# First convolution: float32r high/low split products with a double-buffered splitting pipeline across ScalarE, VectorE and TensorE

A Trainium2 kernel in raw Bass, reviewed for correctness before it was run.

## The reference

~~~python
import numpy as np
import jax
import jax.numpy as jnp
def _softmax(x, axis=-1):
    return jax.nn.softmax(x, axis=axis)
def _gelu(x):
    return jax.nn.gelu(x, approximate=True)
def _silu(x):
    return jax.nn.silu(x)
def _sigmoid(x):
    return jax.nn.sigmoid(x)
def _layernorm(x, axis=-1, eps=1e-05):
    m = jnp.mean(x, axis=axis, keepdims=True)
    v = jnp.var(x, axis=axis, keepdims=True)
    return (x - m) / jnp.sqrt(v + eps)
def _scatter_add(tgt, idx, src, axis=0):
    return tgt.at[idx].add(src)
def _segment_sum(src, seg, n):
    return jax.ops.segment_sum(src, seg, n)
kernel_name = 'mk_metaformer_d2_conv_nchw512_r4_e0ccdc'
def setup_inputs(seed: int=0):
    np.random.seed(seed)
    _w = jnp.asarray
    def _rec_inputs():
        import jax
        import jax.numpy as jnp
        _gk = jax.random.key(seed)
        x = -0.0001329 + 0.9999 * jax.random.normal(jax.random.fold_in(_gk, 1), (16, 128, 24, 24), jnp.float32)
        return x
    x = _rec_inputs()
    def _L0_conv_setup():
        import jax, jax.numpy as jnp
        import numpy as np
        from jax import lax
        DW_HASH_CH = 1337
        DW_HASH_KH = 7919
        DW_HASH_KW = 2971
        DW_HASH_LAYER = 104729
        SIGN_HASH_A = 4099
        SIGN_HASH_B = 6151
        SIGN_HASH_C = 14887
        CHANNELS = 128
        KH, KW = (7, 7)
        CODEBOOK_SIZE = 1024
        LAYER_ID = 3
        STRIDE = (1, 1)
        PADDING = ((3, 3), (3, 3))
        def _hash_tables():
            ch = np.arange(CHANNELS).reshape(CHANNELS, 1, 1)
            kh = np.arange(KH).reshape(1, KH, 1)
            kw = np.arange(KW).reshape(1, 1, KW)
            idx = (ch * DW_HASH_CH + kh * DW_HASH_KH + kw * DW_HASH_KW + LAYER_ID * DW_HASH_LAYER) % CODEBOOK_SIZE
            bits = (ch * SIGN_HASH_A + kh * SIGN_HASH_B + kw * SIGN_HASH_C + LAYER_ID * (SIGN_HASH_A + 29)) % 2
            signs = bits.astype(np.float32) * 2.0 - 1.0
            return (jnp.asarray(idx), jnp.asarray(signs))
        _IDX, _SIGNS = _hash_tables()
        key = jax.random.key(seed)
        k1, k2 = jax.random.split(key)
        x = jax.random.normal(k1, (16, CHANNELS, 24, 24), dtype=jnp.float32)
        codebook = jax.random.normal(k2, (CODEBOOK_SIZE,), dtype=jnp.float32) * 0.01
        bias = jnp.zeros((CHANNELS,), dtype=jnp.float32)
        return {'x': x, 'codebook': codebook, 'bias': bias}
    _L0_conv_all = _L0_conv_setup()
    _L0_conv_in = {k: v for k, v in _L0_conv_all.items() if k in ('codebook', 'bias')}
    del _L0_conv_all
    def _L0_ffn_setup():
        import jax, jax.numpy as jnp
        import numpy as np
        D_MODEL = 128
        D_FF = 512
        NUM_EXPERTS = 8
        TOP_K = 2
        key = jax.random.key(seed)
        k_x, k_g, k_w1, k_w2 = jax.random.split(key, 4)
        x = jax.random.normal(k_x, (8, 1024, D_MODEL), dtype=jnp.float32)
        Wg = jax.random.normal(k_g, (D_MODEL, NUM_EXPERTS), dtype=jnp.float32) * (1.0 / np.sqrt(D_MODEL))
        W1 = jax.random.normal(k_w1, (NUM_EXPERTS, D_MODEL, D_FF), dtype=jnp.float32) * (1.0 / np.sqrt(D_MODEL))
        W2 = jax.random.normal(k_w2, (NUM_EXPERTS, D_FF, D_MODEL), dtype=jnp.float32) * (1.0 / np.sqrt(D_FF))
        return {'x': x, 'Wg': Wg, 'W1': W1, 'W2': W2}
    _L0_ffn_all = _L0_ffn_setup()
    _L0_ffn_in = {k: v for k, v in _L0_ffn_all.items() if k in ('Wg', 'W1', 'W2')}
    del _L0_ffn_all
    def _L1_conv_setup():
        import jax, jax.numpy as jnp
        from jax import lax
        import numpy as np
        UP = 2
        DOWN = 2
        PADDING = (11, 10, 11, 10)
        GAIN = float(np.sqrt(2.0))
        SLOPE = 0.2
        CLAMP = 256.0
        UP_TAPS = 12
        IN_CUTOFF = 8.0
        OUT_CUTOFF = 8.0
        IN_HALF_WIDTH = 6.0
        OUT_HALF_WIDTH = 6.0
        TEMP_FS = 32.0
        def _design_lowpass(numtaps, cutoff, width, fs):
            nyq = fs / 2.0
            atten = 2.285 * (numtaps - 1) * np.pi * (width / nyq) + 7.95
            if atten > 50.0:
                beta = 0.1102 * (atten - 8.7)
            elif atten > 21.0:
                beta = 0.5842 * (atten - 21.0) ** 0.4 + 0.07886 * (atten - 21.0)
            else:
                beta = 0.0
            m = np.arange(numtaps) - (numtaps - 1) / 2.0
            c = cutoff / nyq
            h = c * np.sinc(c * m)
            h = h * np.kaiser(numtaps, beta)
            h = h / np.sum(h)
            return h.astype(np.float32)
        def _upfirdn2d_sep(x, f, up, down, pad, gain):
            N, C, H, W = x.shape
            fr = f[::-1].astype(x.dtype)
            kH = fr.reshape(1, 1, -1, 1)
            kW = fr.reshape(1, 1, 1, -1)
            px0, px1, py0, py1 = pad
            xr = x.reshape(N * C, 1, H, W)
            xr = lax.conv_general_dilated(xr, kH, window_strides=(down, 1), padding=((py0, py1 + up - 1), (0, 0)), lhs_dilation=(up, 1))
            xr = lax.conv_general_dilated(xr, kW, window_strides=(1, down), padding=((0, 0), (px0, px1 + up - 1)), lhs_dilation=(1, up))
            Ho, Wo = (xr.shape[2], xr.shape[3])
            return xr.reshape(N, C, Ho, Wo) * gain
        key = jax.random.key(seed)
        k1, k2 = jax.random.split(key)
        x = jax.random.normal(k1, (8, 128, 16, 16), dtype=jnp.float32)
        bias = jax.random.normal(k2, (128,), dtype=jnp.float32) * 0.1
        up_filter = jnp.asarray(_design_lowpass(UP_TAPS, IN_CUTOFF, IN_HALF_WIDTH * 2, TEMP_FS))
        down_filter = jnp.asarray(_design_lowpass(UP_TAPS, OUT_CUTOFF, OUT_HALF_WIDTH * 2, TEMP_FS))
        return {'x': x, 'bias': bias, 'up_filter': up_filter, 'down_filter': down_filter}
    _L1_conv_all = _L1_conv_setup()
    _L1_conv_in = {k: v for k, v in _L1_conv_all.items() if k in ('bias', 'up_filter', 'down_filter')}
    del _L1_conv_all
    def _L1_ffn_setup():
        import jax, jax.numpy as jnp
        import numpy as np
        TOP_K = 2
        key = jax.random.key(seed)
        k0, k1, k2, k3, k4 = jax.random.split(key, 5)
        B, S, D, F, E = (1, 512, 128, 256, 8)
        scale = 0.02
        hidden_states = jax.random.normal(k0, (B, S, D), dtype=jnp.float32)
        router_w = jax.random.normal(k1, (D, E), dtype=jnp.float32) * scale
        w1 = jax.random.normal(k2, (E, D, F), dtype=jnp.float32) * scale
        w2 = jax.random.normal(k3, (E, F, D), dtype=jnp.float32) * scale
        w3 = jax.random.normal(k4, (E, D, F), dtype=jnp.float32) * scale
        return {'hidden_states': hidden_states, 'router_w': router_w, 'w1': w1, 'w2': w2, 'w3': w3}
    _L1_ffn_all = _L1_ffn_setup()
    _L1_ffn_in = {k: v for k, v in _L1_ffn_all.items() if k in ('router_w', 'w1', 'w2', 'w3')}
    del _L1_ffn_all
    return {'x': x, 'L0_conv_codebook': _L0_conv_in['codebook'], 'L0_conv_bias': _L0_conv_in['bias'], 'L0_ffn_Wg': _L0_ffn_in['Wg'], 'L0_ffn_W1': _L0_ffn_in['W1'], 'L0_ffn_W2': _L0_ffn_in['W2'], 'L1_conv_bias': _L1_conv_in['bias'], 'L1_conv_up_filter': _L1_conv_in['up_filter'], 'L1_conv_down_filter': _L1_conv_in['down_filter'], 'L1_ffn_router_w': _L1_ffn_in['router_w'], 'L1_ffn_w1': _L1_ffn_in['w1'], 'L1_ffn_w2': _L1_ffn_in['w2'], 'L1_ffn_w3': _L1_ffn_in['w3']}
def reference(x, L0_conv_codebook, L0_conv_bias, L0_ffn_Wg, L0_ffn_W1, L0_ffn_W2, L1_conv_bias, L1_conv_up_filter, L1_conv_down_filter, L1_ffn_router_w, L1_ffn_w1, L1_ffn_w2, L1_ffn_w3):
    import jax
    import jax.numpy as jnp
    def _L0_conv_ref(x, codebook, bias):
        import jax, jax.numpy as jnp
        import numpy as np
        from jax import lax
        DW_HASH_CH = 1337
        DW_HASH_KH = 7919
        DW_HASH_KW = 2971
        DW_HASH_LAYER = 104729
        SIGN_HASH_A = 4099
        SIGN_HASH_B = 6151
        SIGN_HASH_C = 14887
        CHANNELS = 128
        KH, KW = (7, 7)
        CODEBOOK_SIZE = 1024
        LAYER_ID = 3
        STRIDE = (1, 1)
        PADDING = ((3, 3), (3, 3))
        def _hash_tables():
            ch = np.arange(CHANNELS).reshape(CHANNELS, 1, 1)
            kh = np.arange(KH).reshape(1, KH, 1)
            kw = np.arange(KW).reshape(1, 1, KW)
            idx = (ch * DW_HASH_CH + kh * DW_HASH_KH + kw * DW_HASH_KW + LAYER_ID * DW_HASH_LAYER) % CODEBOOK_SIZE
            bits = (ch * SIGN_HASH_A + kh * SIGN_HASH_B + kw * SIGN_HASH_C + LAYER_ID * (SIGN_HASH_A + 29)) % 2
            signs = bits.astype(np.float32) * 2.0 - 1.0
            return (jnp.asarray(idx), jnp.asarray(signs))
        _IDX, _SIGNS = _hash_tables()
        weight = codebook[_IDX] * _SIGNS.astype(codebook.dtype)
        weight = weight[:, None, :, :]
        out = lax.conv_general_dilated(x, weight, window_strides=STRIDE, padding=PADDING, dimension_numbers=('NCHW', 'OIHW', 'NCHW'), feature_group_count=CHANNELS)
        return out + bias[None, :, None, None]
    def _L0_ffn_ref(x, Wg, W1, W2):
        import jax, jax.numpy as jnp
        import numpy as np
        D_MODEL = 128
        D_FF = 512
        NUM_EXPERTS = 8
        TOP_K = 2
        B, S, D = x.shape
        E = Wg.shape[-1]
        router_logits = jnp.einsum('bsd,de->bse', x, Wg)
        top_logits, top_idx = jax.lax.top_k(router_logits, TOP_K)
        top_w = jax.nn.softmax(top_logits, axis=-1)
        combine = jnp.sum(jax.nn.one_hot(top_idx, E, dtype=x.dtype) * top_w[..., None], axis=-2)
        xt = x.reshape(B * S, D)
        cw = combine.reshape(B * S, E)
        out = jnp.zeros_like(xt)
        for e in range(E):
            h = jax.nn.silu(xt @ W1[e]) @ W2[e]
            out = out + cw[:, e:e + 1] * h
        return out.reshape(B, S, D)
    def _L1_conv_ref(x, bias, up_filter, down_filter):
        import jax, jax.numpy as jnp
        from jax import lax
        import numpy as np
        UP = 2
        DOWN = 2
        PADDING = (11, 10, 11, 10)
        GAIN = float(np.sqrt(2.0))
        SLOPE = 0.2
        CLAMP = 256.0
        UP_TAPS = 12
        IN_CUTOFF = 8.0
        OUT_CUTOFF = 8.0
        IN_HALF_WIDTH = 6.0
        OUT_HALF_WIDTH = 6.0
        TEMP_FS = 32.0
        def _design_lowpass(numtaps, cutoff, width, fs):
            nyq = fs / 2.0
            atten = 2.285 * (numtaps - 1) * np.pi * (width / nyq) + 7.95
            if atten > 50.0:
                beta = 0.1102 * (atten - 8.7)
            elif atten > 21.0:
                beta = 0.5842 * (atten - 21.0) ** 0.4 + 0.07886 * (atten - 21.0)
            else:
                beta = 0.0
            m = np.arange(numtaps) - (numtaps - 1) / 2.0
            c = cutoff / nyq
            h = c * np.sinc(c * m)
            h = h * np.kaiser(numtaps, beta)
            h = h / np.sum(h)
            return h.astype(np.float32)
        def _upfirdn2d_sep(x, f, up, down, pad, gain):
            N, C, H, W = x.shape
            fr = f[::-1].astype(x.dtype)
            kH = fr.reshape(1, 1, -1, 1)
            kW = fr.reshape(1, 1, 1, -1)
            px0, px1, py0, py1 = pad
            xr = x.reshape(N * C, 1, H, W)
            xr = lax.conv_general_dilated(xr, kH, window_strides=(down, 1), padding=((py0, py1 + up - 1), (0, 0)), lhs_dilation=(up, 1))
            xr = lax.conv_general_dilated(xr, kW, window_strides=(1, down), padding=((0, 0), (px0, px1 + up - 1)), lhs_dilation=(1, up))
            Ho, Wo = (xr.shape[2], xr.shape[3])
            return xr.reshape(N, C, Ho, Wo) * gain
        y = _upfirdn2d_sep(x, up_filter, UP, 1, PADDING, float(UP * UP))
        y = y + bias[None, :, None, None]
        y = jnp.where(y >= 0, y, y * SLOPE) * GAIN
        y = jnp.clip(y, -CLAMP, CLAMP)
        y = _upfirdn2d_sep(y, down_filter, 1, DOWN, (0, 0, 0, 0), 1.0)
        return y
    def _L1_ffn_ref(hidden_states, router_w, w1, w2, w3):
        import jax, jax.numpy as jnp
        import numpy as np
        TOP_K = 2
        B, S, D = hidden_states.shape
        E = router_w.shape[1]
        x = hidden_states.reshape(-1, D)
        T = x.shape[0]
        router_logits = x @ router_w
        probs = jax.nn.softmax(router_logits.astype(jnp.float32), axis=-1)
        routing_weights, selected_experts = jax.lax.top_k(probs, TOP_K)
        routing_weights = routing_weights / routing_weights.sum(axis=-1, keepdims=True)
        routing_weights = routing_weights.astype(x.dtype)
        combine = jnp.zeros((T, E), dtype=x.dtype).at[jnp.arange(T)[:, None], selected_experts].add(routing_weights)
        gate = jax.nn.silu(jnp.einsum('td,edf->tef', x, w1))
        up = jnp.einsum('td,edf->tef', x, w3)
        h = gate * up * combine[:, :, None]
        out = jnp.einsum('tef,efd->td', h, w2)
        return out.reshape(B, S, D)
    def _gn(v, G=32, eps=1e-05):
        B_, C_, H_, W_ = v.shape
        g = v.reshape(B_, G, C_ // G, H_, W_)
        m = jnp.mean(g, axis=(2, 3, 4), keepdims=True)
        s = jnp.var(g, axis=(2, 3, 4), keepdims=True)
        return ((g - m) / jnp.sqrt(s + eps)).reshape(v.shape)
    def _ln_c(v, eps=1e-06):
        m = jnp.mean(v, axis=1, keepdims=True)
        s = jnp.var(v, axis=1, keepdims=True)
        return (v - m) / jnp.sqrt(s + eps)
    def _ln_t(v, eps=1e-05):
        m = jnp.mean(v, axis=-1, keepdims=True)
        s = jnp.var(v, axis=-1, keepdims=True)
        return (v - m) / jnp.sqrt(s + eps)
    def _to_tokens(v):
        B_, C_, H_, W_ = v.shape
        return v.reshape(B_, C_, H_ * W_).transpose(0, 2, 1)
    def _from_tokens(t, like):
        B_, C_, H_, W_ = like.shape
        return t.transpose(0, 2, 1).reshape(B_, C_, H_, W_)
    x = x + _L0_conv_ref(_ln_c(x), L0_conv_codebook, L0_conv_bias)
    t = _to_tokens(x)
    t = t + _L0_ffn_ref(_ln_t(t), L0_ffn_Wg, L0_ffn_W1, L0_ffn_W2)
    x = _from_tokens(t, x)
    x = x + _L1_conv_ref(_ln_c(x), L1_conv_bias, L1_conv_up_filter, L1_conv_down_filter)
    t = _to_tokens(x)
    t = t + _L1_ffn_ref(_ln_t(t), L1_ffn_router_w, L1_ffn_w1, L1_ffn_w2, L1_ffn_w3)
    x = _from_tokens(t, x)
    return x
_drawn_inputs = setup_inputs
def setup_inputs(seed=0):
    import zlib
    import numpy as np
    out = dict(_drawn_inputs(seed))
    spreads = {'L0_conv_bias': (0.0, 0.1)}
    factors = {'L1_ffn_router_w': 8.0, 'L1_ffn_w1': 8.0, 'L1_ffn_w2': 8.0, 'L1_ffn_w3': 8.0}
    for name, (base, spread) in spreads.items():
        noise = np.random.default_rng([zlib.crc32(name.encode()), seed]).standard_normal(out[name].shape)
        drawn = base * np.exp(spread * noise) if base else spread * noise
        out[name] = jnp.asarray(drawn.astype(out[name].dtype))
    for name, factor in factors.items():
        out[name] = (out[name] * factor).astype(out[name].dtype)
    return out
~~~

## The kernel before

This version passed the check below.

Parts that the change does not touch are left out, as marked.

~~~python
from contextlib import ExitStack, contextmanager
import numpy as np
import concourse.bass as bass
from concourse import mybir
F32 = mybir.dt.float32
F32R = mybir.dt.float32r
BF16 = mybir.dt.bfloat16
I32 = mybir.dt.int32
U32 = mybir.dt.uint32
ALU = mybir.AluOpType
ACT = mybir.ActivationFunctionType
AX = mybir.AxisListType
P = 128
IMAGES, SIDE = 16, 24
PIXELS = SIDE * SIDE
TOKENS = IMAGES * PIXELS
TILES = TOKENS // P
EXPERTS = 8
FF = 512
BLOCKS = 2 * TILES + EXPERTS
TABLE = BLOCKS + 8
REGION = TOKENS + P
SPARE = TABLE - 2 * TILES
PAY = 132
DEST, WEIGHT = P, P + 1
NORM_STEPS, PICK_STEPS, PLACE_STEPS = 3, 6, 4
CGS, CIN, RPAD = 4, 32, 32
TAPS, HALO = 7, 3
WPAD = SIDE + 2 * HALO
NW = IMAGES * SIDE
KLEN = TAPS * P
WRING = 4
ROWS = 5
TPX = ROWS * SIDE
QT = 5
IG = 4
IMAGE_GROUPS = IMAGES // IG
GROUPS = IMAGE_GROUPS * QT
NC = IG * P
CHOICES = 2 * IG
ANSWERS = GROUPS * TPX * CHOICES
FIR = 12
UP = 58
PAIRS = UP // 2
PPX = 2 * UP
N_UP = 2 * ROWS + 4
N_DOWN = 2 * ROWS
GAIN = float(np.sqrt(2.0))
@contextmanager
def stage_semaphores(nc, prefix):
    taken = []
    def named(name):
        taken.append(nc.alloc_semaphore(name=prefix + name))
        return taken[-1]
    yield named
    nc.clear_and_free_semaphores(taken)
    nc.all_engine_barrier()
def pixels(q):
    return (ROWS if q < QT - 1 else SIDE - ROWS * (QT - 1)) * SIDE
def tile_of(dram, ig, q):
    v = dram.rearrange("(n p) c -> p n c", p=PIXELS)
    return v[q * TPX:q * TPX + pixels(q), bass.ds(ig * IG, IG), :]
def need(eng, sem, value, beat=None):
    if isinstance(value, int) and value <= 0:
        return
    eng.wait_ge(sem, value)
    if beat is not None:
        eng.sem_inc(beat, 1)
def last_user(n, ring, turn):
    return n - ring if n >= ring else max(m for m in range(turn) if m % ring == n) - turn
def groups(eng, step, between=None):
    for q in range(QT):
        step(0, q)
    if between is not None:
        between()
    with eng.Fori(1, IMAGE_GROUPS) as ig:
        for q in range(QT):
            step(ig, q)
def before(ig, q):
    if q:
        return ig, q - 1
    return None if isinstance(ig, int) and ig == 0 else (ig - 1, QT - 1)
class Chain:
    def __init__(self, eng, sem, base=0):
        self.eng, self.sem, self.base, self.n = eng, sem, base, 0
    def after(self, ins, beat=None):
        ins.then_inc(self.sem, 1)
        self.n += 1
        need(self.eng, self.sem, self.base + self.n, beat)
def conv0_phase(nc, io, x1d):
    with ExitStack() as ctx:
        sb = lambda n, s, d=F32: ctx.enter_context(nc.sbuf_tensor(n, s, d))
        sem = ctx.enter_context(stage_semaphores(nc, ""))
        x = sb("c0_x", [P, NW, CIN])
        pad = sb("c0_pad", [P, CIN, IMAGES, WPAD])
        sq = sb("c0_sq", [P, NW, CIN])
        part = sb("c0_part", [P, NW])
        rstd = sb("c0_rstd", [P, NW])
        wring = sb("c0_w", [P, WRING, KLEN])
        tmp = sb("c0_tmp", [P, 2, NW])
        bias = sb("c0_bias", [P, CIN])
        mean_w = sb("c0_meanw", [P, P])
        check = sb("c0_check", [P, 2, NW])
        osign = sb("c0_osign", [P, 2])
        ps_stat = [ctx.enter_context(nc.psum_tensor(f"c0_ps{i}", [P, 512], F32)) for i in range(4)]
        ps = [ctx.enter_context(nc.psum_tensor(f"c0_acc{i}", [P, 512], F32)) for i in range(4)]
        mean_w_in = sem("c0_mean_w_in")
        consts_in, x_in = sem("c0_consts_in"), [sem(f"c0_x_in{i}") for i in range(4)]
        w_in = [sem(f"c0_w_in{i}") for i in range(WRING)]
        padded, sums, mean_ready, centred = sem("c0_padded"), sem("c0_sums"), sem("c0_mean"), sem("c0_centred")
        var_summed, var_ready, std_ready = sem("c0_var_summed"), sem("c0_var_ready"), sem("c0_std_ready")
        squared, chain, rstd_ready, normed = sem("c0_squared"), sem("c0_chain"), sem("c0_rstd_ready"), sem("c0_normed")
        acc_ready, acc_free, x1_ready, stored = sem("c0_acc_ready"), sem("c0_acc_free"), sem("c0_x1_ready"), sem("c0_stored")
        Q = NW // 4
        PER_STORE = 8
        block = ctx.enter_context(nc.Block())
        def store(eng, cg):
            eng.wait_ge(x1_ready, CIN)
            for n in range(0, IMAGES, PER_STORE):
                eng.dma_start(
                    x1d[:, n * SIDE:(n + PER_STORE) * SIDE, cg * CIN:(cg + 1) * CIN],
                    x[cg * RPAD:cg * RPAD + SIDE, n * SIDE:(n + PER_STORE) * SIDE, :]).then_inc(stored, 16)
        def normalise(vector, n):
            v = pad[:, :, n, HALO:HALO + SIDE]
            return vector.tensor_tensor(v, v, rstd[:, n * SIDE:(n + 1) * SIDE].unsqueeze(1).to_broadcast([P, CIN, SIDE]), ALU.mult)
        @block.sync
        def _(sp):
            for q in range(4):
                sp.dma_start(x[:, q * Q:(q + 1) * Q, :], io["xh"][:, q * Q:(q + 1) * Q, :]).then_inc(x_in[q], 16)
            with sp.Fori(0, CIN // WRING) as it:
                for s in range(WRING):
                    sp.wait_ge(acc_free, WRING * it + s + 1)
                    sp.dma_start(wring[:, s, :], io["w0"][bass.ds(WRING * it + s, 1)].rearrange("a p k -> p (a k)")
                                 ).then_inc(w_in[s], 16)
            store(sp, 0)
            store(sp, 1)
            sp.wait_ge(stored, 16 * IMAGES // PER_STORE * CGS)
        @block.gpsimd
        def _(pool):
            nc.gpsimd.memset(pad[:, :, :, 0:HALO], 0.0).then_inc(padded, 1)
            nc.gpsimd.memset(pad[:, :, :, HALO + SIDE:], 0.0).then_inc(padded, 1)
            for q in range(4):
                pool.wait_ge(rstd_ready, q + 1)
                normalise(nc.gpsimd, 4 * q + 3).then_inc(normed, 1)
        @block.scalar
        def _(act):
            act.dma_start(mean_w[:], io["mean_w"]).then_inc(mean_w_in, 16)
            act.wait_ge(x_in[1], 16)
            for dst, name in ((bias[:], "bias0"), (check[:], "check"), (osign[:], "osign")):
                act.dma_start(dst, io[name]).then_inc(consts_in, 16)
            for q in range(4):
                act.wait_ge(centred, q + 1)
                src = pad[:, :, 4 * q:4 * q + 4, HALO:HALO + SIDE].rearrange("p c n w -> p n w c")
                for k in range(4):
                    ins = nc.scalar.activation(sq[:, q * Q + k * SIDE:q * Q + (k + 1) * SIDE, :], src[:, k], ACT.Square)
                ins.then_inc(squared, 1)
            for q in range(4):
                act.wait_ge(var_ready, q + 1)
                cols = slice(q * Q, (q + 1) * Q)
                nc.scalar.activation(rstd[:, cols], rstd[:, cols], ACT.Sqrt).then_inc(std_ready, 1)
            store(act, 2)
            store(act, 3)
        @block.tensor
        def _(pe):
            pe.wait_ge(mean_w_in, 16)
            def mean(q):
                pe.wait_ge(sums, q + 1)
                nc.tensor.matmul(ps_stat[q][:, 0:Q], mean_w[:], part[:, q * Q:(q + 1) * Q], start=True, stop=True
                                 ).then_inc(mean_ready, 1)
            def variance(q):
                pe.wait_ge(squared, q + 1)
                for c in range(CIN):
                    ins = nc.tensor.matmul(ps_stat[q][:, 0:Q], mean_w[:], sq[:, q * Q:(q + 1) * Q, c], start=c == 0, stop=c == CIN - 1)
                ins.then_inc(var_summed, 1)
            mean(0)
            mean(1)
            for q in range(4):
                if q < 2:
                    mean(q + 2)
                variance(q)
            pe.wait_ge(normed, 8)
            pe.wait_ge(padded, 2)
            with pe.Fori(0, CIN // WRING) as it:
                for s in range(WRING):
                    pe.wait_ge(w_in[s], 16 * it + 16)
                    pe.wait_ge(acc_free, WRING * it + s + 1)
                    for kw in range(TAPS):
                        ins = nc.tensor.matmul(ps[s][:, 0:NW], wring[:, s, kw * P:(kw + 1) * P],
                                               pad[:, bass.ds(WRING * it + s, 1), :, kw:kw + SIDE].rearrange("p a n w -> p (a n) w"),
                                               start=kw == 0, stop=kw == TAPS - 1)
                    ins.then_inc(acc_ready, 1)
        @block.vector
        def _(dve):
            dve.sem_inc(acc_free, WRING)
            ch = Chain(dve, chain)
            def add_up(q):
                cols = slice(q * Q, (q + 1) * Q)
                dve.wait_ge(x_in[q], 16)
                nc.vector.tensor_reduce(part[:, cols], x[:, cols, :], AX.X, ALU.add).then_inc(sums, 1)
            def centre(q):
                dve.wait_ge(mean_ready, q + 1)
                for k in range(4):
                    c = slice(q * Q + k * SIDE, q * Q + (k + 1) * SIDE)
                    ins = nc.vector.tensor_tensor(
                        pad[:, :, 4 * q + k, HALO:HALO + SIDE].rearrange("p c w -> p w c"), x[:, c, :],
                        ps_stat[q][:, k * SIDE:(k + 1) * SIDE].unsqueeze(2).to_broadcast([P, SIDE, CIN]), ALU.subtract)
                ins.then_inc(centred, 1)
            add_up(0)
            for q in range(4):
                if q < 3:
                    add_up(q + 1)
                centre(q)
            dve.wait_ge(consts_in, 48)
            for q in range(4):
                cols = slice(q * Q, (q + 1) * Q)
                dve.wait_ge(var_summed, q + 1)
                nc.vector.tensor_scalar(rstd[:, cols], ps_stat[q][:, 0:Q], 1e-6, None, ALU.add).then_inc(var_ready, 1)
                dve.wait_ge(std_ready, q + 1)
                ch.after(nc.vector.reciprocal(rstd[:, cols], rstd[:, cols]))
                ch.after(nc.vector.tensor_tensor(rstd[:, cols], rstd[:, cols], check[:, 0, cols], ALU.mult))
                dve.sem_inc(rstd_ready, 1)
                for k in range(3):
                    ins = normalise(nc.vector, 4 * q + k)
                ins.then_inc(normed, 1)
            base = ch.n
            with dve.Fori(0, CIN // WRING) as it:
                step = Chain(dve, chain, base + 2 * WRING * it)
                for s in range(WRING):
                    dve.wait_ge(acc_ready, WRING * it + s + 1)
                    ins = nc.vector.scalar_tensor_tensor(tmp[:, s % 2, :], ps[s][:, 0:NW], osign[:, s % 2:s % 2 + 1], check[:, 1, :],
                                                         ALU.mult, ALU.mult)
                    step.after(ins)
                    dve.sem_inc(acc_free, 1)
                    xr = x[:, :, bass.ds(WRING * it + s, 1)].rearrange("p n a -> p (n a)")
                    step.after(nc.vector.scalar_tensor_tensor(xr, tmp[:, s % 2, :], bias[:, bass.ds(WRING * it + s, 1)], xr,
                                                              ALU.add, ALU.add))
                    dve.sem_inc(x1_ready, 1)
class Routing:
    def __init__(self, nc, ctx):
        sb = lambda n, s, d=F32: ctx.enter_context(nc.sbuf_tensor(n, s, d))
        self.x = sb("x", [P, GROUPS, IG, P])
        self.ident = sb("ident", [P, P])
        self.before = sb("before", [P, P], BF16)
        self.ones = sb("ones", [P, P], BF16)
        self.blank = sb("blank", [P, EXPERTS, PAY])
        self.iota8 = sb("iota8", [P, CHOICES, EXPERTS])
        self.region = sb("region", [P, IG * EXPERTS])
        self.block_no = sb("block_no", [1, TABLE])
        self.dest = sb("dest", [P, GROUPS, CHOICES], I32)
        self.wg = sb("wg", [P, 2, EXPERTS])
        self.table = sb("table", [1, 2, TABLE], I32)
        self.gh = sb("gh", [P, N_UP * PPX], F32R)
        self.gl = sb("gl", [P, N_UP * PPX], F32R)
        self.down = sb("down", [P, N_DOWN * TPX])
class ExpertWeights:
    def __init__(self, nc, ctx, layer):
        sb = lambda n, d=F32: ctx.enter_context(nc.sbuf_tensor(f"{n}_{layer}", [P, EXPERTS * FF], d))
        self.w1h, self.w1l, self.w2 = sb("w1h", F32R), sb("w1l", F32R), sb("w2")
        self.w1f = self.w1l[:].bitcast(F32)
def weights_load(wt, eng, io, layer, w_in):
    k2 = FF // P if layer == 0 else FF // P // 2
    eng.dma_start(wt.w1f, io[f"w1_{layer}"].rearrange("p e f -> p (e f)")).then_inc(w_in, 16)
    eng.dma_start(wt.w2[:].rearrange("p (e k) -> p e k", e=EXPERTS)[:, :, 0:k2 * P],
                  io[f"w2_{layer}"].rearrange("p e c d -> p e (c d)")).then_inc(w_in, 16)
class Norm:
    def __init__(self, nc, ctx, sem, name, eps):
        sb = lambda n, s: ctx.enter_context(nc.sbuf_tensor(f"{name}_{n}", s, F32))
        self.nc, self.eps = nc, eps
        self.stats, self.mv = sb("stats", [P, IG, 6]), sb("mv", [P, IG, 2])
        self.rstd = sb("rstd", [P, IG])
        self.chain, self.beat = sem(f"{name}_chain"), sem(f"{name}_beat")
        self.var_ready, self.std_ready, self.applied = (sem(f"{name}_{n}") for n in ("var", "std", "applied"))
def norm_measure(m, dve, ig, q, x):
    nc, px, g = m.nc, pixels(q), QT * ig + q
    ch = Chain(dve, m.chain, NORM_STEPS * g)
    for t in range(IG):
        ins = nc.vector.bn_stats(m.stats[0:px, t, :], x[:, t, :])
    ch.after(ins, m.beat)
    for t in range(IG):
        ins = nc.vector.bn_aggr(m.mv[0:px, t, :], m.stats[0:px, t, :])
    ch.after(ins)
    nc.vector.tensor_scalar(m.rstd[0:px], m.mv[0:px, :, 1], m.eps, None, ALU.add).then_inc(m.var_ready, 1)
def norm_root(m, act, ig, q):
    px = pixels(q)
# ... lines 285 to 291 left out
def norm_apply(m, dve, ig, q, out, x):
    px = pixels(q)
    for t in range(IG):
        ins = m.nc.vector.tensor_scalar(out[:, t, :], x[:, t, :], m.mv[0:px, t, 0:1], m.rstd[0:px, t:t + 1],
                                           ALU.subtract, ALU.mult)
    ins.then_inc(m.applied, 1)
class Router:
    def __init__(self, nc, ctx, sem, r, layer, xs):
        sb = lambda n, s, d=F32: ctx.enter_context(nc.sbuf_tensor(f"r{layer}_{n}", s, d))
        ps = lambda n: ctx.enter_context(nc.psum_tensor(f"r{layer}_ps_{n}", [P, 512], F32))
# ... lines 302 to 315 left out
        self.t_e, self.t_prev, self.t_j, self.t_f = (sb(f"tab{i}", [1, TABLE]) for i in range(4))
        self.ps_t, self.ps_l, self.ps_rank = ps("t"), ps("l"), ps("rank")
        self.scattered = [sem(f"scattered{q}") for q in range(QT)]
        (self.chain, self.pool_beat, self.xn_ready, self.turned, self.xnt_ready, self.logits_ready,
# ... lines 320 to 326 left out
def route_normalise(ro, dve, ig, q):
    px = pixels(q)
    if isinstance(ig, int) and ig == 0 and q == 0:
        dve.wait_ge(ro.cleared, 2)
    need(dve, ro.scattered[q], 16 * CHOICES * ig)
    ro.nc.vector.tensor_copy(
        ro.xn[0:px, q, :, :, DEST].bitcast(I32),
        ro.r.dest[0:px, bass.ds(QT * ig + q, 1), :].rearrange("p a (t k) -> p k (a t)", k=2))
    norm_apply(ro.norm, dve, ig, q, ro.xn[0:px, q, 0, :, 0:P],
                    ro.r.x[0:px, bass.ds(QT * ig + q, 1)].rearrange("p a t c -> p (a t) c"))
def route_copy_rows(ro, act, ig, q):
    px = pixels(q)
    need(act, ro.norm.applied, QT * ig + q + 1)
    ro.nc.scalar.activation(ro.xn[0:px, q, 1, :, 0:P], ro.xn[0:px, q, 0, :, 0:P], ACT.Copy).then_inc(ro.xn_ready, 1)
def route_turn(ro, pe, ig, q):
    px, g = pixels(q), QT * ig + q
    need(pe, ro.norm.applied, g + 1)
    need(pe, ro.xnt_ready, g)
    for t in range(IG):
        ins = ro.nc.tensor.transpose(ro.ps_t[:, t * P:t * P + px], ro.xn[0:px, q, 0, t, 0:P], ro.r.ident[0:px, 0:px])
    ins.then_inc(ro.turned, 1)
def route_copy_turned(ro, act, ig, q):
    px, g = pixels(q), QT * ig + q
    need(act, ro.turned, g + 1)
    need(act, ro.logits_ready, g)
    ro.nc.scalar.activation(ro.xnt[:, :, 0:px], ro.ps_t[:].rearrange("p (t x) -> p t x", x=P)[:, :, 0:px], ACT.Copy
                              ).then_inc(ro.xnt_ready, 1)
def route_logits(ro, pe, ig, q):
# ... lines 355 to 357 left out
    for t in range(IG):
        ins = ro.nc.tensor.matmul(ro.ps_l[0:px, t * EXPERTS:(t + 1) * EXPERTS], ro.xnt[:, t, 0:px],
                                    ro.r.wg[:, ro.layer, :], start=True, stop=True)
    ins.then_inc(ro.logits_ready, 1)
def route_pick(ro, dve, ig, q):
# ... lines 363 to 369 left out
    for t in range(IG):
        ins = nc.vector.max_index(ro.top_at[0:px, t, :], ro.top[0:px, t, :], cols(t))
    nc.vector.tensor_tensor(ro.gap[0:px], ro.top[0:px, :, 1], ro.top[0:px, :, 0], ALU.subtract).then_inc(ro.gap_ready, 1)
    ch.after(ins)
    ch.after(nc.vector.tensor_copy(ro.at[0:px].rearrange("p (t k) -> p t k", k=2), ro.top_at[0:px, :, 0:2]))
    ch.after(nc.vector.tensor_tensor(ro.onehot[0:px].rearrange("p t k e -> p (t k) e"), ro.r.iota8[0:px],
                                     ro.at[0:px].unsqueeze(2).to_broadcast([px, CHOICES, EXPERTS]), ALU.is_equal))
    ch.after(nc.vector.tensor_tensor(ro.picked[0:px], ro.onehot[0:px, :, 0, :], ro.onehot[0:px, :, 1, :], ALU.add))
    dve.sem_inc(ro.picked_ready, 1)
    nc.vector.tensor_reduce(ro.group_sum[0:px], ro.picked[0:px].rearrange("p t e -> p e t"), AX.X, ALU.add
                            ).then_inc(ro.chain, 1)
def route_exponent(ro, act, ig, q):
# ... lines 382 to 384 left out
def route_ranks(ro, pe, ig, q):
    nc, px, g = ro.nc, pixels(q), QT * ig + q
    need(pe, ro.picked_ready, g + 1)
    out = lambda t: ro.ps_rank[0:px, t * EXPERTS:IG * EXPERTS]
    nc.tensor.matmul(out(0), ro.r.before[0:px, 0:px], ro.picked[0:px].rearrange("p t e -> p (t e)"), start=True, stop=False)
    for t in range(IG - 1):
        nc.tensor.matmul(out(t + 1), ro.r.ones[0:px, 0:px],
                         ro.picked[0:px, t, :].unsqueeze(1).to_broadcast([px, IG - 1 - t, EXPERTS]), start=False, stop=False)
    nc.tensor.matmul(out(0), ro.r.ones[:, 0:px], ro.earlier[:].unsqueeze(1).to_broadcast([P, IG, EXPERTS]),
                     start=False, stop=True).then_inc(ro.rank_ready, 1)
def route_place(ro, dve, ig, q):
    nc, px, g = ro.nc, pixels(q), QT * ig + q
    ch = Chain(dve, ro.chain, (PICK_STEPS + PLACE_STEPS) * g + PICK_STEPS)
    need(dve, ro.exp_ready, g + 1)
    nc.vector.tensor_scalar(ro.den[0:px], ro.ex[0:px], 1.0, None, ALU.add)
    need(dve, ro.rank_ready, g + 1)
    need(dve, ro.chain, ch.base)
    nc.vector.tensor_tensor(ro.earlier[0:px], ro.earlier[0:px], ro.group_sum[0:px], ALU.add)
    ch.after(nc.vector.tensor_tensor(ro.rank[0:px], ro.ps_rank[0:px, 0:IG * EXPERTS], ro.r.region[0:px], ALU.add))
    nc.vector.reciprocal(ro.xn[0:px, q, 0, :, WEIGHT], ro.den[0:px])
    rank = ro.rank[0:px].rearrange("p (t e) -> p t e", e=EXPERTS).unsqueeze(2).to_broadcast([px, IG, 2, EXPERTS])
    ch.after(nc.vector.tensor_tensor(ro.prod[0:px], ro.onehot[0:px], rank, ALU.mult))
    nc.vector.tensor_tensor(ro.xn[0:px, q, 1, :, WEIGHT], ro.ex[0:px], ro.xn[0:px, q, 0, :, WEIGHT], ALU.mult)
    ch.after(nc.vector.tensor_reduce(ro.slot_f[0:px], ro.prod[0:px].rearrange("p t k e -> p (t k) e"), AX.X, ALU.add))
    need(dve, ro.scattered[q], 16 * CHOICES * ig)
    ch.after(nc.vector.tensor_copy(ro.slot[0:px, q], ro.slot_f[0:px]))
    dve.sem_inc(ro.slot_ready, 1)
def route_scatter(ro, pool, ig, q):
    px, g = pixels(q), QT * ig + q
    need(pool, ro.xn_ready, g + 1, ro.pool_beat)
    need(pool, ro.slot_ready, g + 1, ro.pool_beat)
    for t in range(IG):
        for k in range(2):
            c = 2 * t + k
            ro.nc.gpsimd.indirect_dma_start(ro.xs, bass.IndirectOffsetOnAxis(ap=ro.slot[0:px, q, c:c + 1], axis=0),
                                              ro.xn[0:px, q, k, t, :], None).then_inc(ro.scattered[q], 16)
def route_count_all(ro, pe):
    pe.wait_ge(ro.chain, (PICK_STEPS + PLACE_STEPS) * GROUPS)
    ro.nc.tensor.matmul(ro.ps_rank[:, 0:EXPERTS], ro.r.ones[:], ro.earlier[:], start=True, stop=True
                          ).then_inc(ro.counted, 1)
def route_make_table(ro, dve):
# ... lines 426 to 428 left out
    ch.after(nc.vector.tensor_copy(ro.count[:], ro.ps_rank[:, 0:EXPERTS]))
    nc.vector.tensor_tensor(ro.tail_i[:], ro.count[0:1], r.region[0:1, 0:EXPERTS], ALU.add).then_inc(ro.tail_ready, 1)
    ch.after(nc.vector.tensor_scalar(ro.nblk_i[:], ro.count[:], float(P - 1), None, ALU.add))
    ch.after(nc.vector.tensor_scalar(ro.nblk_i[:], ro.nblk_i[:], 7, None, ALU.arith_shift_right))
    ch.after(nc.vector.tensor_copy(ro.nblk[:], ro.nblk_i[:]))
    ch.after(nc.vector.tensor_copy(ro.upto[:, 0:1], ro.nblk[:, 0:1]))
    for e in range(1, EXPERTS):
        ch.after(nc.vector.tensor_tensor(ro.upto[:, e:e + 1], ro.upto[:, e - 1:e], ro.nblk[:, e:e + 1], ALU.add))
    wide = lambda v: v[0:1, :].unsqueeze(1).to_broadcast([1, TABLE, EXPERTS])
    ch.after(nc.vector.tensor_tensor(ro.passed[:], r.block_no[:].unsqueeze(2).to_broadcast([1, TABLE, EXPERTS]), wide(ro.upto), ALU.is_ge))
    t_e, t_prev, t_j, t_f = ro.t_e, ro.t_prev, ro.t_j, ro.t_f
    ch.after(nc.vector.tensor_reduce(t_e[:], ro.passed[:], AX.X, ALU.add))
    ch.after(nc.vector.tensor_tensor(ro.passed[:], ro.passed[:], wide(ro.nblk), ALU.mult))
    ch.after(nc.vector.tensor_reduce(t_prev[:], ro.passed[:], AX.X, ALU.add))
    ch.after(nc.vector.tensor_tensor(t_j[:], r.block_no[:], t_prev[:], ALU.subtract))
    ch.after(nc.vector.tensor_scalar(t_j[:], t_j[:], float(P), None, ALU.mult))
    ch.after(nc.vector.scalar_tensor_tensor(t_f[:], t_e[:], float(REGION), t_j[:], ALU.mult, ALU.add))
    nc.vector.tensor_copy(r.table[:, 0, :], t_f[:])
    ch.after(nc.vector.tensor_scalar(t_e[:], t_e[:], float(EXPERTS - 1), None, ALU.min))
    n, shift = TABLE, 1
    while shift < 8:
        n -= shift
        ch.after(nc.vector.scalar_tensor_tensor(t_e[:, 0:n], t_e[:, shift:shift + n], float(EXPERTS ** shift), t_e[:, 0:n],
                                                ALU.mult, ALU.add))
        shift *= 2
    nc.vector.tensor_copy(r.table[:, 1, 0:n], t_e[:, 0:n])
def route_store_tails(ro, sp):
    sp.wait_ge(ro.tail_ready, 1)
    for e in range(EXPERTS):
        end = sp.value_load(ro.tail_i[0:1, e:e + 1], min_val=0, max_val=EXPERTS * REGION - P)
        sp.dma_start(ro.xs[bass.ds(end, P), :], ro.r.blank[:, e, :]).then_inc(ro.tails, 16)
    sp.wait_ge(ro.tails, 16 * EXPERTS)
def route_finish(ro, pool):
    for q in range(QT):
        pool.wait_ge(ro.scattered[q], 16 * CHOICES * IMAGE_GROUPS)
def route0_phase(nc, io, r, wt, xs, src):
    with ExitStack() as ctx:
        sem = ctx.enter_context(stage_semaphores(nc, "r0_"))
        ro = Router(nc, ctx, sem, r, 0, xs)
        fa, fb = (ctx.enter_context(nc.sbuf_tensor(n, [P, N_UP * PPX], F32)) for n in ("factor_a", "factor_b"))
        before_f = ctx.enter_context(nc.sbuf_tensor("before_f", [P, P], F32))
        down_b = ctx.enter_context(nc.sbuf_tensor("down_b", [P, N_DOWN * TPX], F32))
        x_in = [sem(f"x_in{q}") for q in range(QT)]
        consts_in, blank_in, init, w_in, w_split, factors_in, g_ready, gh_ready, blank_out = (
            sem(n) for n in ("consts_in", "blank_in", "init", "w_in", "w_split", "factors_in", "g", "gh", "blank_out"))
        block = ctx.enter_context(nc.Block())
        LAST = (IMAGE_GROUPS - 1, QT - 1)
        @block.sync
        def _(sp):
            def load(ig, q):
                px = pixels(q)
                need(sp, ro.norm.applied, QT * (ig - 1) + q + 1)
                for row in range(px // SIDE):
                    sp.dma_start(r.x[row * SIDE:(row + 1) * SIDE, bass.ds(QT * ig + q, 1)].rearrange("p a t c -> p (a t) c"),
                                 src[ROWS * q + row].rearrange("(n w) c -> w n c", w=SIDE)[:, bass.ds(IG * ig, IG), :]
                                 ).then_inc(x_in[q], 16)
            def load_weights():
                for dst, name in ((fa, "up_a"), (fb, "up_b"), (r.down, "down_a"), (down_b, "down_b")):
                    sp.dma_start(dst[:], io[name].rearrange("p m k -> p (m k)")).then_inc(factors_in, 16)
                weights_load(wt, sp, io, 0, w_in)
            groups(sp, load, load_weights)
            sp.wait_ge(blank_in, 16)
            route_store_tails(ro, sp)
        @block.scalar
        def _(act):
# ... lines 494 to 501 left out
            def step(ig, q):
                last = before(ig, q)
                norm_root(ro.norm, act, ig, q)
                if last:
                    route_exponent(ro, act, *last)
                route_copy_rows(ro, act, ig, q)
                route_copy_turned(ro, act, ig, q)
            groups(act, step)
            route_exponent(ro, act, *LAST)
            act.wait_ge(w_in, 32)
            nc.scalar.activation(wt.w1h[:], wt.w1f, ACT.Copy).then_inc(w_split, 1)
            act.wait_ge(g_ready, 1)
            nc.scalar.activation(r.gh[:], fa[:], ACT.Copy).then_inc(gh_ready, 1)
            act.wait_ge(blank_out, 16)
        @block.gpsimd
        def _(pool):
# ... lines 518 to 520 left out
            route_finish(ro, pool)
        @block.tensor
        def _(pe):
            pe.wait_ge(consts_in, 16 * 8)
            pe.wait_ge(init, 2)
            def step(ig, q):
                last = before(ig, q)
                if last:
                    route_ranks(ro, pe, *last)
                route_turn(ro, pe, ig, q)
                route_logits(ro, pe, ig, q)
# ... lines 532 to 535 left out
        def _(dve):
            dve.wait_ge(consts_in, 16 * 8)
            nc.vector.tensor_copy(r.before[:], before_f[:]).then_inc(init, 1)
            def step(ig, q):
                last = before(ig, q)
                need(dve, x_in[q], 16 * (pixels(q) // SIDE) * (ig + 1), ro.norm.beat)
                norm_measure(ro.norm, dve, ig, q, r.x[0:pixels(q), bass.ds(QT * ig + q, 1)].rearrange("p a t c -> p (a t) c"))
                if last:
                    route_pick(ro, dve, *last)
                norm_scale(ro.norm, dve, ig, q)
                route_normalise(ro, dve, ig, q)
                if last:
                    route_place(ro, dve, *last)
            groups(dve, step)
            route_pick(ro, dve, *LAST)
            dve.wait_ge(factors_in, 64)
            nc.vector.scalar_tensor_tensor(fa[:], fa[:], 4.0, fb[:], ALU.mult, ALU.mult).then_inc(g_ready, 1)
            route_place(ro, dve, *LAST)
            route_make_table(ro, dve)
            nc.vector.tensor_tensor(r.down[:], r.down[:], down_b[:], ALU.mult)
            dve.wait_ge(gh_ready, 1)
            nc.vector.tensor_tensor(r.gl[:], fa[:], r.gh[:].bitcast(F32), ALU.subtract)
            dve.wait_ge(w_split, 1)
            nc.vector.tensor_tensor(wt.w1l[:], wt.w1f, wt.w1h[:].bitcast(F32), ALU.subtract)
def expert_phase(nc, r, wt, layer, xs, ys):
    chunks = FF // P if layer == 0 else FF // P // 2
    HID = chunks * P
    with ExitStack() as ctx:
        sb = lambda n, s, d=F32: ctx.enter_context(nc.sbuf_tensor(f"e{layer}_{n}", s, d))
        sem = ctx.enter_context(stage_semaphores(nc, f"e{layer}_"))
        ps = lambda n: [ctx.enter_context(nc.psum_tensor(f"e{layer}_ps_{n}{i}", [P, 512], F32)) for i in range(2)]
        U, AHEAD = 8, 7
# ... lines 568 to 579 left out
        STEPS = BLOCKS // U
# ... lines 581 to 587 left out
        def _(sp):
            row = lambda b: sp.value_load(r.table[0:1, 0, bass.ds(b, 1)], min_val=0, max_val=EXPERTS * REGION + (SPARE - 1) * P)
            def load(b, slot, again):
                start = row(b)
                if again:
                    sp.wait_ge(x_split, b - U + 1)
                sp.dma_start(xg[:, slot, :], xs[bass.ds(start, P), :]).then_inc(x_in[slot], 16)
            for s in range(AHEAD):
                load(s, s, False)
# ... lines 597 to 613 left out
        def _(pe):
# ... lines 615 to 618 left out
            def turn_x(b, s, turn_no, early):
                pe.wait_ge(x_in[s % U], 16 * (turn_no + 1))
                if not early:
                    pe.wait_ge(x_split, b - 1)
                nc.tensor.transpose(ps_x[s % 2][:, 0:P], xg[:, s % U, 0:P], r.ident[:]).then_inc(x_turned, 1)
            def first_product(b, s, w, early):
                pe.wait_ge(x_split, b + 1)
# ... lines 626 to 702 left out
        def _(dve):
            def split(b, s, turn_no, early):
                dve.wait_ge(x_turned, b + 1)
                if not early:
# ... lines 707 to 740 left out
class Answers:
    def __init__(self, nc, ctx, sem, r, ys, ring):
        self.nc, self.r, self.ring = nc, r, ring
        self.places = ys[0:ANSWERS].rearrange("(g p n) c -> p g (n c)", p=TPX, n=CHOICES)
        self.y = ctx.enter_context(nc.sbuf_tensor(f"answers_{ring}", [P, ring, IG, 2, P], F32))
        self.y_in = [sem(f"y_in{i}") for i in range(ring)]
        self.half, self.added, self.beat = sem("half"), sem("added"), sem("add_beat")
def answers_load(an, sp, ig, q):
    px, s = pixels(q), q % an.ring
    need(sp, an.added, QT * ig + last_user(q, an.ring, QT) + 1)
    sp.dma_start(an.y[0:px, s].rearrange("p t k c -> p (t k c)"),
                 an.places[0:px, bass.ds(QT * ig + q, 1), :].rearrange("p a n -> p (a n)")).then_inc(an.y_in[s], 16)
def answers_add(an, eng, vector, ig, q):
    px, s, g = pixels(q), q % an.ring, QT * ig + q
    per_turn = len(range(s, QT, an.ring))
    x = an.r.x[0:px, bass.ds(g, 1)].rearrange("p a t c -> p (a t) c")
    need(eng, an.y_in[s], 16 * (per_turn * ig + q // an.ring + 1), an.beat)
    vector.tensor_tensor(x, x, an.y[0:px, s, :, 0, :], ALU.add).then_inc(an.half, 1)
    need(eng, an.half, g + 1, an.beat)
    vector.tensor_tensor(x, x, an.y[0:px, s, :, 1, :], ALU.add).then_inc(an.added, 1)
def conv1_phase(nc, io, r, wt, xs, ys):
    with ExitStack() as ctx:
        sb = lambda n, s, d=F32: ctx.enter_context(nc.sbuf_tensor(f"c1_{n}", s, d))
# ... lines 764 to 767 left out
        R = 10
# ... lines 769 to 771 left out
        ps_y = [ctx.enter_context(nc.psum_tensor(f"c1_py{i}", [P, 512], F32)) for i in range(2)]
        ps_z = [ctx.enter_context(nc.psum_tensor(f"c1_pz{i}", [P, 512], F32)) for i in range(3)]
# ... lines 774 to 777 left out
        AHEAD = 7
        LAG = 8
        up_w = lambda m: slice(m * PPX, (m + 1) * PPX)
        last_pair = lambda q: min(ROWS * q + 2 * ROWS - 1, PAIRS - 1)
        MEASURE, ROOT, SCALE, HIGH, SPLIT = ([ROWS * q - n for q in range(QT)] for n in (8, 6, 5, 4, 3))
        DOWN = [last_pair(q) + LAG for q in range(QT)]
# ... lines 784 to 791 left out
        def turns(eng, step):
            def turn(it):
                for n in range(PAIRS):
                    step(it, n)
# ... lines 796 to 816 left out
        def _(pool):
            nc.gpsimd.memset(xf[:], 0.0).then_inc(xf_clear, 1)
            def add(ig, q):
                if not isinstance(ig, int) or ig < IMAGE_GROUPS:
                    answers_add(an, pool, nc.gpsimd, ig, q)
            def turn(ig):
                for q in range(QT):
                    add(ig + (q + AHEAD) // QT, (q + AHEAD) % QT)
# ... lines 825 to 880 left out
        def _(act):
# ... lines 882 to 885 left out
            def high_x(ig, q):
                px = pixels(q)
                need(act, lnc.applied, QT * ig + q + 1)
                need(act, y_raw, PAIRS * (ig - 1) + last_pair(q) + 1)
                nc.scalar.activation(xh[0:px, q], xf[0:px, q % 2], ACT.Copy).then_inc(xh_ready, 1)
            def copy_y(ig, p):
                need(act, y_raw, PAIRS * ig + p + 1)
                need(act, y_leaky, PAIRS * ig + last_user(p, 2, PAIRS) + 1)
                nc.scalar.activation(a[0:PPX, p % 2, :], ps_y[p % 2][0:PPX, :], ACT.Copy).then_inc(y_copied, 1)
            def step(it, n):
                for ig, p in pair(it, n):
# ... lines 897 to 909 left out
            turns(act, step)
            act.wait_ge(w_in, 32)
            nc.scalar.activation(wt.w1h[:], wt.w1f, ACT.Copy).then_inc(w_split, 1)
        @block.vector
        def _(dve):
# ... lines 915 to 934 left out
            def leaky(ig, p):
# ... lines 936 to 938 left out
                nc.vector.scalar_tensor_tensor(c[0:PPX, p % R, :], a[0:PPX, p % 2, :], 0.2, a[0:PPX, p % 2, :],
                                               ALU.mult, ALU.max).then_inc(y_leaky, 1)
                need(dve, y_leaky, i + 1)
                nc.vector.tensor_scalar(c[0:PPX, p % R, :], c[0:PPX, p % R, :], clamp, -clamp, ALU.min, ALU.max
                                        ).then_inc(y_clip, 1)
            def sum_z(ig, q):
                px, g = pixels(q), QT * ig + q
                need(dve, down_done, PAIRS * ig + last_pair(q) + 1)
                x = r.x[0:px, bass.ds(g, 1)].rearrange("p a t c -> p (a t c)")
                nc.vector.scalar_tensor_tensor(x, ps_z[q % 3][0:px, :], GAIN, x, ALU.mult, ALU.add).then_inc(z_added, 1)
                need(dve, z_added, g + 1, ro.norm.beat)
                norm_measure(ro.norm, dve, ig, q, r.x[0:px, bass.ds(g, 1)].rearrange("p a t c -> p (a t) c"))
# ... lines 951 to 1060 left out
def metaformer(nc, io, out):
    dram = lambda n, rows, cols: nc.dram_tensor(n, (rows, cols), F32).ap()
    x1 = nc.dram_tensor("x1", (SIDE, NW, P), F32).ap()
# ... lines 1064 to 1076 left out
def kernel(**inputs):
# ... lines 1078 to 1081 left out
    io = {k[3:]: nc.dram_tensor(k, v.shape, mybir.dt.from_np(v.dtype), kind="ExternalInput").ap() for k, v in arrays.items()}
    out = nc.dram_tensor("out", (TOKENS, P), F32, kind="ExternalOutput").ap()
# ... lines 1084 to 1087 left out
~~~

## The change

The first convolution replaces its seven fp32 matmuls per channel with 21 float32r matmuls. Weights and padded pixels are each split into a rounded high part and a remainder, and low×high, high×low and high×high accumulate in one PSUM group. ScalarE writes the high parts and VectorE the remainders one channel ahead, into two-slot buffers that TensorE reads. The weight ring gets its own release semaphore, `w_free`, so its loads no longer wait for an accumulator to be evacuated.

~~~diff
--- before.py
+++ after.py
@@ -96,8 +96,10 @@
         sq = sb("c0_sq", [P, NW, CIN])
         part = sb("c0_part", [P, NW])
         rstd = sb("c0_rstd", [P, NW])
         wring = sb("c0_w", [P, WRING, KLEN])
+        wh, wl = sb("c0_wh", [P, 2, KLEN], F32R), sb("c0_wl", [P, 2, KLEN], F32R)
+        ph, pl = sb("c0_ph", [P, 2, IMAGES, WPAD], F32R), sb("c0_pl", [P, 2, IMAGES, WPAD], F32R)
         tmp = sb("c0_tmp", [P, 2, NW])
         bias = sb("c0_bias", [P, CIN])
         mean_w = sb("c0_meanw", [P, P])
         check = sb("c0_check", [P, 2, NW])
@@ -110,8 +112,9 @@
         padded, sums, mean_ready, centred = sem("c0_padded"), sem("c0_sums"), sem("c0_mean"), sem("c0_centred")
         var_summed, var_ready, std_ready = sem("c0_var_summed"), sem("c0_var_ready"), sem("c0_std_ready")
         squared, chain, rstd_ready, normed = sem("c0_squared"), sem("c0_chain"), sem("c0_rstd_ready"), sem("c0_normed")
         acc_ready, acc_free, x1_ready, stored = sem("c0_acc_ready"), sem("c0_acc_free"), sem("c0_x1_ready"), sem("c0_stored")
+        w_free, high_ready, split_ready, act_beat = (sem(n) for n in ("c0_w_free", "c0_high", "c0_split", "c0_act_beat"))
         Q = NW // 4
         PER_STORE = 8
         block = ctx.enter_context(nc.Block())
         def store(eng, cg):
@@ -128,9 +131,9 @@
             for q in range(4):
                 sp.dma_start(x[:, q * Q:(q + 1) * Q, :], io["xh"][:, q * Q:(q + 1) * Q, :]).then_inc(x_in[q], 16)
             with sp.Fori(0, CIN // WRING) as it:
                 for s in range(WRING):
-                    sp.wait_ge(acc_free, WRING * it + s + 1)
+                    sp.wait_ge(w_free, WRING * it + s + 1)
                     sp.dma_start(wring[:, s, :], io["w0"][bass.ds(WRING * it + s, 1)].rearrange("a p k -> p (a k)")
                                  ).then_inc(w_in[s], 16)
             store(sp, 0)
             store(sp, 1)
@@ -157,8 +160,19 @@
             for q in range(4):
                 act.wait_ge(var_ready, q + 1)
                 cols = slice(q * Q, (q + 1) * Q)
                 nc.scalar.activation(rstd[:, cols], rstd[:, cols], ACT.Sqrt).then_inc(std_ready, 1)
+            act.wait_ge(normed, 8)
+            act.wait_ge(padded, 2)
+            with act.Fori(0, CIN // WRING) as it:
+                for s in range(WRING):
+                    act.wait_ge(w_in[s], 16 * it + 16)
+                    act.sem_inc(act_beat, 1)
+                    act.wait_ge(acc_ready, WRING * it + s + 1)
+                    act.sem_inc(act_beat, 1)
+                    nc.scalar.activation(wh[:, s % 2], wring[:, s], ACT.Copy)
+                    nc.scalar.activation(ph[:, s % 2], pad[:, bass.ds(WRING * it + s, 1)].rearrange("p a n w -> p (a n) w"), ACT.Copy
+                                         ).then_inc(high_ready, 1)
             store(act, 2)
             store(act, 3)
         @block.tensor
         def _(pe):
@@ -177,22 +191,24 @@
             for q in range(4):
                 if q < 2:
                     mean(q + 2)
                 variance(q)
-            pe.wait_ge(normed, 8)
-            pe.wait_ge(padded, 2)
+            pe.sem_inc(acc_ready, 2)
             with pe.Fori(0, CIN // WRING) as it:
                 for s in range(WRING):
-                    pe.wait_ge(w_in[s], 16 * it + 16)
+                    pe.wait_ge(split_ready, WRING * it + s + 1)
                     pe.wait_ge(acc_free, WRING * it + s + 1)
-                    for kw in range(TAPS):
-                        ins = nc.tensor.matmul(ps[s][:, 0:NW], wring[:, s, kw * P:(kw + 1) * P],
-                                               pad[:, bass.ds(WRING * it + s, 1), :, kw:kw + SIDE].rearrange("p a n w -> p (a n) w"),
-                                               start=kw == 0, stop=kw == TAPS - 1)
+                    h = s % 2
+                    parts = ((wl, ph), (wh, pl), (wh, ph))
+                    for n in range(3 * TAPS):
+                        kw, (w, v) = n // 3, parts[n % 3]
+                        ins = nc.tensor.matmul(ps[s][:, 0:NW], w[:, h, kw * P:(kw + 1) * P], v[:, h, :, kw:kw + SIDE],
+                                               start=n == 0, stop=n == 3 * TAPS - 1)
                     ins.then_inc(acc_ready, 1)
         @block.vector
         def _(dve):
             dve.sem_inc(acc_free, WRING)
+            dve.sem_inc(w_free, WRING)
             ch = Chain(dve, chain)
             def add_up(q):
                 cols = slice(q * Q, (q + 1) * Q)
                 dve.wait_ge(x_in[q], 16)
@@ -221,21 +237,33 @@
                 dve.sem_inc(rstd_ready, 1)
                 for k in range(3):
                     ins = normalise(nc.vector, 4 * q + k)
                 ins.then_inc(normed, 1)
+            dve.wait_ge(normed, 8)
+            def split(i, s):
+                h = s % 2
+                dve.wait_ge(high_ready, i + 1)
+                nc.vector.tensor_tensor(wl[:, h], wring[:, s % WRING], wh[:, h].bitcast(F32), ALU.subtract).then_inc(w_free, 1)
+                nc.vector.tensor_tensor(pl[:, h], pad[:, bass.ds(i, 1)].rearrange("p a n w -> p (a n) w"), ph[:, h].bitcast(F32),
+                                        ALU.subtract).then_inc(split_ready, 1)
             base = ch.n
-            with dve.Fori(0, CIN // WRING) as it:
+            def turn(it, last):
                 step = Chain(dve, chain, base + 2 * WRING * it)
                 for s in range(WRING):
-                    dve.wait_ge(acc_ready, WRING * it + s + 1)
-                    ins = nc.vector.scalar_tensor_tensor(tmp[:, s % 2, :], ps[s][:, 0:NW], osign[:, s % 2:s % 2 + 1], check[:, 1, :],
-                                                         ALU.mult, ALU.mult)
-                    step.after(ins)
+                    i = WRING * it + s
+                    if not (last and s == WRING - 1):
+                        split(i + 1, s + 1)
+                    dve.wait_ge(acc_ready, i + 3)
+                    step.after(nc.vector.scalar_tensor_tensor(tmp[:, s % 2, :], ps[s][:, 0:NW], osign[:, s % 2:s % 2 + 1],
+                                                              check[:, 1, :], ALU.mult, ALU.mult))
                     dve.sem_inc(acc_free, 1)
-                    xr = x[:, :, bass.ds(WRING * it + s, 1)].rearrange("p n a -> p (n a)")
-                    step.after(nc.vector.scalar_tensor_tensor(xr, tmp[:, s % 2, :], bias[:, bass.ds(WRING * it + s, 1)], xr,
-                                                              ALU.add, ALU.add))
+                    xr = x[:, :, bass.ds(i, 1)].rearrange("p n a -> p (n a)")
+                    step.after(nc.vector.scalar_tensor_tensor(xr, tmp[:, s % 2, :], bias[:, bass.ds(i, 1)], xr, ALU.add, ALU.add))
                     dve.sem_inc(x1_ready, 1)
+            split(0, 0)
+            with dve.Fori(0, CIN // WRING - 1) as it:
+                turn(it, False)
+            turn(CIN // WRING - 1, True)
 class Routing:
     def __init__(self, nc, ctx):
         sb = lambda n, s, d=F32: ctx.enter_context(nc.sbuf_tensor(n, s, d))
         self.x = sb("x", [P, GROUPS, IG, P])
~~~

## The check

The check is the build for the chip, then a run in the instruction-level simulator with its race detector on. The run must end, and the outputs must be finite and agree with the reference within bounds. The ways it can end:

A. it passes
B. a data race: two accesses to the same memory (SBUF, PSUM or DRAM) that nothing orders, a PSUM bank conflict among them
C. a semaphore race: a wait that different increments can meet, or an increment or clear that is not ordered with a wait and can change what the wait sees
D. deadlock or hang: instructions wait on each other for ever, whether the build finds the cycle, the simulator stops, or the run times out
E. NaN or inf turns up in an output or on the way
F. wrong values: finite, but they differ from the reference by more than the check allows
G. a read of memory that was never written or still holds another tile's data, or an access out of bounds
H. the build refuses the kernel: no space, an operand or instruction that the hardware rules do not allow, or a check of the builder such as low-precision accumulation
I. the chip stops the program with an error

## The review, before the run

Let i = WRING*it + s, running 0..31.

**wh and ph (two slots).** ScalarE writes, VectorE and TensorE read. Before it overwrites slot i%2, ScalarE runs `act.wait_ge(acc_ready, WRING * it + s + 1)`. TensorE seeds `pe.sem_inc(acc_ready, 2)`, so a value of i+1 means group i-2 is complete, and that group was the slot's last TensorE reader. VectorE's reads for i-2 precede that group through `split_ready`. The first two channels pass on the seed alone. Safe.

**wl and pl (two slots).** `split(i + 1, s + 1)` overwrites what group i-1 read. VectorE waited for `acc_ready` ≥ i+2 in the previous turn, which is exactly group i-1. The `high_ready` path implies the same. TensorE waits for `split_ready` ≥ i+1 before it reads. The increment sits on the `pl` instruction, which follows `wl` in order on the same engine, a pattern already used for `centred`. Safe.

**wring (four slots).** `w_free` starts at 4 and rises once per `wl` subtraction. The load for i waits for i+1, so subtraction i-4 is done. ScalarE's copy of that slot came earlier, because VectorE waited on `high_ready`. `w_in[s]` has only one DMA in flight, since the next is issued only after ScalarE has consumed the previous count. VectorE is ordered behind the DMA through ScalarE. Safe.

**pad.** ScalarE waits `normed` ≥ 8 and `padded` ≥ 2. VectorE waits `normed` ≥ 8, which covers GpSimd's images and its own writes, and gets the halo through `high_ready`. TensorE no longer reads `pad`, so dropping its two waits is sound.

**PSUM.** There are still eight banks. Group i reuses bank s after `acc_free` ≥ i+1, so i-4 is evacuated. VectorE waits `acc_ready` ≥ i+3, which is 2 + (i+1). Each group starts at n=0 and stops at n=20.

**Counts.** VectorE runs seven loop trips plus `turn(CIN // WRING - 1, True)`, giving 32 evacuations and 32 `x1_ready` increments. Splits are one up front, 28 in the loop and three in the tail, which is 32. The largest index split inside the loop is 28, and the last in the tail is 31. For s+1 = 4, `s % WRING` and `s % 2` both give 0, matching channel i+1. The chain base is 8 + 8·it, with eight steps per turn. `act_beat` is never waited on and does no harm.

**Deadlock.** Split i+1 needs ScalarE step i+1, which needs group i-1 and the load of i+1. That load needs subtraction i-3. All of these precede evacuation i, so no cycle exists.

**Space.** `x` 49152, `pad` 61440 and `sq` 49152 make 159744 bytes per partition. `part` and `rstd` add 3072, `wring` 14336, `wh` and `wl` 14336, and `ph` and `pl` 7680. `tmp`, `check`, `bias`, `mean_w` and `osign` add 6792. The total is 205960. The Trainium skill's page on SBUF gives about 208 KiB usable, or 212992, so roughly 7 KB is left. The routing state cannot be resident here: `r.x` alone is 40960 bytes, and the earlier 183944 bytes plus that would already have overflowed.

**Shapes and dtypes.** The moving operand `v[:, h, :, kw:kw+SIDE]` is [128, 16, 24], as before, against 384 output columns. Both operands are float32r and written as float32r. The subtraction through `.bitcast(F32)` is the form already used for `r.gl` and `wt.w1l`. All four new buffers are fully written, halo included, before they are read.

**Numerics.** Only low×low is dropped. Convolution outputs are small beside the residual, so routing flips are unlikely. The same split is already used for the layer-0 expert weights `w1` and the second convolution's up filter.

**Least trusted place.** The float32r moving operand now has rows of 24 out of a pitch of 30 and starts at odd element offsets when `kw` is odd. The float32r data visible elsewhere gives no example of that. The inner count is even and the start is 4-byte aligned, which meets the documented element-alignment rule. The thin SBUF margin comes second.

Chances: A 83%, B 3%, C 2%, D 2%, E 1%, F 3%, G 1%, H 4%, I 1%.
Forecast: A

## The result

The version passed the check.

## Which parts matter

Each of these was run through the same check:

- the change without its part at lines 161 to 161 (from `store(act, 2)`) of the kernel before: deadlocked ("DeadlockException: Deadlock detected! / simulate(): machine quiescent with 7 timeline(s) still parked — deadlock: /   core 0 I-11782: parked on SemWait { wait: SyncWait { sync_type: semaphore, id: 125, ant_name: Some("c0_w_free"), wait_mode: sem_ge_reg, wait_value: None, wait_reg: Some("SP_tmp_63") }, receive_overhead_ns: 0 }")
- the change without its part at lines 181 to 190 (from `pe.wait_ge(normed, 8)`) of the kernel before: failed with a data race ("RaceCondition: Single-core race (core 0) / WRITE(c0_wh) without proper synchronization with prior op READ(c0_wh) which is DVE instruction #45, but this WRITE is only synchronized with DVE instructions through #44. / Prior Instruction I-677 : DVE TensorTensor wait:S[c0_high]>=1 out=[dt.float32r@c0_wl_set:[[1792, 128], [1, 896]]] in=[dt.float32@c0_w_set:[[3584, 128], [1, 896]], dt.float32@c0_wh_set:[[1792, 128], [1, 896]]] op=AluOpType.subtract  update:S[c0_w_free]++1")
- the change without its part at lines 195 to 238 (from `ch = Chain(dve, chain)`) of the kernel before: read memory that it had not written, or went out of bounds ("RuntimeError: Attempt to read data for psum tensor c0_acc0 (id: 5) accessed memory that's uninitialized")

## Why

Number the channels i = WRING*it + s, 0 to 31. The pass shows that the whole composition holds. Three runs with one part left out show some of the links that carry it.

**Overwriting `wh` and `ph`.** ScalarE writes slot i%2 after `act.wait_ge(acc_ready, WRING * it + s + 1)`. With the seed `pe.sem_inc(acc_ready, 2)`, a value of i+1 means that group i-2, the slot's last matmul reader, is done.

VectorE also reads that slot, and no direct wait by ScalarE covers that read. TensorE does: group i-2 began with `pe.wait_ge(split_ready, WRING * it + s + 1)`, so split i-2 had finished.

The run that kept the old TensorE loop shows this link. The old loop never waits on `split_ready` (it also lacks the seed, which can only make ScalarE's waits later), and the detector reported a write of `c0_wh` against the read by "DVE instruction #45", ordered "through #44".

VectorE issues 4 reductions, 16 centring instructions and 24 in the variance loop before the split, 44 in all. Number 45 is therefore the `wl` subtraction of `split(0, 0)`, which the printed wait `c0_high>=1` confirms. The first write over that slot is ScalarE's for channel 2.

**The seed of 2 and the shifted wait.** With the seed, group g is complete at `acc_ready` = g+3, and VectorE waits `dve.wait_ge(acc_ready, i + 3)`. Leaving the VectorE part out kept the old wait for i+1. The seed alone meets that wait for channel 0, so VectorE read `c0_acc0` before any matmul wrote it. The simulator reported an uninitialized read.

**Overwriting `wl` and `pl`.** `split(i + 1, s + 1)` reuses the slot that group i-1 read. The turn before it waited for (i-1)+3 = i+2, which is group i-1. The `high_ready` wait inside `split` implies the same order, since ScalarE's step for channel i+1 waits for `acc_ready` ≥ i+2.

**The weight ring.** The load for channel i waits for `w_free` ≥ i+1. With the seed of 4, that means the `wl` subtraction of channel i-4 is done. ScalarE's copy of that slot came before it, through `high_ready`.

The run without the ScalarE loop shows the chain. In code order, SP's first four loads use the seed and its fifth, by count, waits for 5. The increment sits on the subtraction in `split(0, 0)`, behind `dve.wait_ge(high_ready, i + 1)`. Only the missing ScalarE loop raises `high_ready`. So SP waits for VectorE, and VectorE waits for an increment that nothing issues. SP's wait on `c0_w_free` is the one line printed of seven parked timelines.

**The ends of the loop.** One split comes before the loop, 28 run in seven trips and three in `turn(CIN // WRING - 1, True)`, 32 in all. Without the guard `if not (last and s == WRING - 1)`, the tail would issue `split(32, 4)`: `pad` has no channel 32, and `high_ready` never reaches 33 (not run).

**Numerics.** The products low×high, high×low and high×high share one PSUM group, from `start=n == 0` to `stop=n == 3 * TAPS - 1`. Only low×low is dropped, and the outputs agreed within the bounds.

**Not settled.** No run isolates SP's move to `w_free`. By count the old wait on `acc_free` would also protect the ring, since evacuation i-4 follows subtraction i-4 on VectorE, so the move appears to buy earlier loads. VectorE's own `dve.wait_ge(normed, 8)` looks covered through `high_ready`. Neither was run alone, and nothing shows whether `act_beat` is needed. The size of the numerical margin and the speed are not shown.

## On a chip

The pass leaves open how precisely float32r products round on silicon and whether 21 such matmuls beat seven fp32 ones; nothing shown measures either. The odd start offsets of the moving operand meet the element-alignment rule on the Trainium skill's page on SBUF, but the chip reads listed there are of VectorE, GpSimd, ScalarE and DMA, not of a TensorE float32r operand.

## The review in hindsight

The forecast was right. The deciding step was the paragraph on `wh` and `ph`, which counted the seed in and then added: "VectorE's reads for i-2 precede that group through `split_ready`." That named the indirect link, and the run with the old TensorE loop raced on exactly that read.

The reading of the evacuation wait, "VectorE waits `acc_ready` ≥ i+3, which is 2 + (i+1)", was confirmed the same way by the uninitialized read of `c0_acc0`. The deadlock paragraph named the chain from load to ScalarE to split that stopped when the ScalarE loop was left out.

The numerics paragraph was thinner. "Convolution outputs are small beside the residual" was stated without a number, although the reference supplies one: 49 taps of scale 0.01 on normalised input give about 0.07, plus a bias of spread 0.1. The pass agrees with the conclusion but does not supply the margin.

`act_beat` was called harmless without asking why the increments stand between the waits, and nothing above answers that.

## What to carry to other kernels

When a semaphore gets a seed, recount every wait on it with the seed included: the run that kept the old wait read PSUM before the first matmul. When a buffer has two readers and its writer waits on only one, find the wait that puts the other reader before that one; in the run with the old TensorE loop, which has no wait on `split_ready`, ScalarE's overwrite was a race. When a new engine stage enters a ring, follow the release back to its first increment, because a missing stage parks the loader as soon as the seed is used up.
